# Edge path of the GNN kernel: second edge layer in plain fp32, one-hot tiles built on VectorE, all later PSUM seeds written by ScalarE

A Trainium2 kernel in raw Bass, reviewed for correctness before it was run.

## The reference

~~~python
import numpy as np
import jax
import jax.numpy as jnp
def _softmax(x, axis=-1):
    return jax.nn.softmax(x, axis=axis)
def _gelu(x):
    return jax.nn.gelu(x, approximate=True)
def _silu(x):
    return jax.nn.silu(x)
def _sigmoid(x):
    return jax.nn.sigmoid(x)
def _layernorm(x, axis=-1, eps=1e-05):
    m = jnp.mean(x, axis=axis, keepdims=True)
    v = jnp.var(x, axis=axis, keepdims=True)
    return (x - m) / jnp.sqrt(v + eps)
def _scatter_add(tgt, idx, src, axis=0):
    return tgt.at[idx].add(src)
def _segment_sum(src, seg, n):
    return jax.ops.segment_sum(src, seg, n)
kernel_name = 'mk_gnn_preln_d1_gnn_r8_3109e3'
def setup_inputs(seed: int=0):
    np.random.seed(seed)
    _w = jnp.asarray
    def _rec_inputs():
        import jax
        import jax.numpy as jnp
        _gk = jax.random.key(seed)
        x = -0.0003713 + 1 * jax.random.normal(jax.random.fold_in(_gk, 1), (6250, 256), jnp.float32)
        _s = jax.random.randint(jax.random.fold_in(_gk, 2), (100000,), 0, 6250, jnp.int32)
        _d = jax.random.randint(jax.random.fold_in(_gk, 3), (100000,), 0, 6250, jnp.int32)
        _loop = jnp.arange(6250, dtype=jnp.int32)
        src = jnp.concatenate([_s, _d, _loop])
        dst = jnp.concatenate([_d, _s, _loop])
        _o = jnp.argsort(dst, stable=True)
        src = src[_o]
        dst = dst[_o]
        edge_attr_65 = 0.000166551 + 1.00014 * jax.random.normal(jax.random.fold_in(_gk, 11), (206250, 65), jnp.float32)
        return (x, src, dst, edge_attr_65)
    x, src, dst, edge_attr_65 = _rec_inputs()
    def _L0_gnn_setup():
        import jax, jax.numpy as jnp
        import numpy as np
        N_NODES = 6250
        N_EDGES = 100000
        D = 256
        F_EDGE = 64
        LN_EPS = 1e-05
        key = jax.random.key(seed)
        ks = jax.random.split(key, 12)
        s = 0.05
        return {'x': jax.random.normal(ks[0], (N_NODES, D), jnp.float32), 'edge_index': jax.random.randint(ks[1], (2, N_EDGES), 0, N_NODES, jnp.int64), 'edge_attr': jax.random.normal(ks[2], (N_EDGES, F_EDGE + 1), jnp.float32), 'W_e1': jax.random.normal(ks[3], (D, F_EDGE), jnp.float32) * s, 'b_e1': jnp.zeros((D,), jnp.float32), 'W_e2': jax.random.normal(ks[4], (D, D), jnp.float32) * s, 'b_e2': jnp.zeros((D,), jnp.float32), 'W_le': jax.random.normal(ks[5], (D, D), jnp.float32) * s, 'b_le': jnp.zeros((D,), jnp.float32), 'W_g1': jax.random.normal(ks[6], (D, D), jnp.float32) * s, 'b_g1': jnp.zeros((D,), jnp.float32), 'ln_g': jnp.ones((D,), jnp.float32), 'ln_b': jnp.zeros((D,), jnp.float32), 'W_g2': jax.random.normal(ks[7], (D, D), jnp.float32) * s, 'b_g2': jnp.zeros((D,), jnp.float32)}
    _L0_gnn_all = _L0_gnn_setup()
    _L0_gnn_in = {k: v for k, v in _L0_gnn_all.items() if k in ('W_e1', 'b_e1', 'W_e2', 'b_e2', 'W_le', 'b_le', 'W_g1', 'b_g1', 'ln_g', 'ln_b', 'W_g2', 'b_g2')}
    del _L0_gnn_all
    return {'x': x, 'src': src, 'dst': dst, 'edge_attr_65': edge_attr_65, 'L0_gnn_W_e1': _L0_gnn_in['W_e1'], 'L0_gnn_b_e1': _L0_gnn_in['b_e1'], 'L0_gnn_W_e2': _L0_gnn_in['W_e2'], 'L0_gnn_b_e2': _L0_gnn_in['b_e2'], 'L0_gnn_W_le': _L0_gnn_in['W_le'], 'L0_gnn_b_le': _L0_gnn_in['b_le'], 'L0_gnn_W_g1': _L0_gnn_in['W_g1'], 'L0_gnn_b_g1': _L0_gnn_in['b_g1'], 'L0_gnn_ln_g': _L0_gnn_in['ln_g'], 'L0_gnn_ln_b': _L0_gnn_in['ln_b'], 'L0_gnn_W_g2': _L0_gnn_in['W_g2'], 'L0_gnn_b_g2': _L0_gnn_in['b_g2']}
def reference(x, src, dst, edge_attr_65, L0_gnn_W_e1, L0_gnn_b_e1, L0_gnn_W_e2, L0_gnn_b_e2, L0_gnn_W_le, L0_gnn_b_le, L0_gnn_W_g1, L0_gnn_b_g1, L0_gnn_ln_g, L0_gnn_ln_b, L0_gnn_W_g2, L0_gnn_b_g2):
    import jax
    import jax.numpy as jnp
    def _L0_gnn_ref(x, edge_index, edge_attr, W_e1, b_e1, W_e2, b_e2, W_le, b_le, W_g1, b_g1, ln_g, ln_b, W_g2, b_g2):
        import jax, jax.numpy as jnp
        import numpy as np
        N_NODES = 6250
        N_EDGES = 100000
        D = 256
        F_EDGE = 64
        LN_EPS = 1e-05
        polarity = jnp.clip(edge_attr[:, 0:1], 0.0, 1.0)
        raw = edge_attr[:, 1:]
        e = jax.nn.relu(raw @ W_e1.T + b_e1) @ W_e2.T + b_e2
        gated = e * (polarity + 0.01)
        edge_emb = gated @ W_le.T + b_le
        src, dst = (edge_index[0], edge_index[1])
        msg = jax.nn.relu(x[src] + edge_emb)
        aggr = jax.ops.segment_sum(msg, dst, num_segments=x.shape[0])
        h = (x + aggr) @ W_g1.T + b_g1
        mu = jnp.mean(h, axis=-1, keepdims=True)
        var = jnp.mean(jnp.square(h - mu), axis=-1, keepdims=True)
        hn = (h - mu) * jax.lax.rsqrt(var + LN_EPS) * ln_g + ln_b
        return jax.nn.relu(hn) @ W_g2.T + b_g2
    edge_index = jnp.stack([src, dst])
    h = jnp.maximum(_layernorm(x, axis=-1), 0.0)
    x = x + _L0_gnn_ref(h, edge_index, edge_attr_65, L0_gnn_W_e1, L0_gnn_b_e1, L0_gnn_W_e2, L0_gnn_b_e2, L0_gnn_W_le, L0_gnn_b_le, L0_gnn_W_g1, L0_gnn_b_g1, L0_gnn_ln_g, L0_gnn_ln_b, L0_gnn_W_g2, L0_gnn_b_g2)
    return x
_drawn_inputs = setup_inputs
def setup_inputs(seed=0):
    import zlib
    import numpy as np
    out = dict(_drawn_inputs(seed))
    spreads = {'L0_gnn_b_e1': (0.0, 2.0),
     'L0_gnn_b_e2': (0.0, 0.445),
     'L0_gnn_b_le': (0.0, 0.1),
     'L0_gnn_b_g1': (0.0, 2.0),
     'L0_gnn_ln_g': (1.0, 0.2),
     'L0_gnn_ln_b': (0.0, 0.1),
     'L0_gnn_b_g2': (0.0, 0.1)}
    factors = {'edge_attr_65': 4.079, 'L0_gnn_W_e1': 4.893}
    for name, (base, spread) in spreads.items():
        noise = np.random.default_rng([zlib.crc32(name.encode()), seed]).standard_normal(out[name].shape)
        drawn = base * np.exp(spread * noise) if base else spread * noise
        out[name] = jnp.asarray(drawn.astype(out[name].dtype))
    for name, factor in factors.items():
        out[name] = (out[name] * factor).astype(out[name].dtype)
    return out
~~~

## The kernel before

This version passed the check below.

Parts that the change does not touch are left out, as marked.

~~~python
import concourse.bass as bass
from concourse import mybir
from contextlib import ExitStack
F32 = mybir.dt.float32
F32R = mybir.dt.float32r
I32 = mybir.dt.int32
ALU = mybir.AluOpType
ACT = mybir.ActivationFunctionType
AX = mybir.AxisListType
N = 6250
E = 206250
D = 256
F = 64
EPS = 1e-05
P = 128
NT = 49
NP = NT * P
LAST = N - (NT - 1) * P
ST = 125
NS = E // ST
TILES = (E + P - 1) // P
FULL = E // P
TAIL = E - FULL * P
UNITS = TILES // 4
GU = 7
GROUPS = (UNITS + GU - 1) // GU
GE = GU * 4 * P
TOP = NP - P
NR = 3
NX = 4
NW = 1
LEAD = 3
NM = 4
FUSE = 7
SPLIT = 9
EDGES = 1
LATE = 8
FIRST = 8
ASIDE = 4
COUNT = 12
OWN = 9
HOLD = 2
NXT = 3
TILE_AFTER = {g: 6 * ((g - 3) // GU) + (g - 3) % GU for g in range(3, GROUPS) if (g - 3) % GU < GU - 1}
NEED = 8
NODE_GROUPS = [(4 * g, min(4, NT - 4 * g)) for g in range((NT + 3) // 4)]
def gnn(nc, x, src, dst, src_m, dst_m, pol_m, pol, first, attrT, W_e1T, b_e1, b_e1r, W_e2, b_e2, W_leT, b_le,
        W_g1T, b_g1, ln_g, ln_b, W_g2T, b_g2, out):
    ctx = ExitStack()
    with ctx:
        tables = nc.dram_tensor("gather_table", [NP, D], F32, kind="Internal").ap()
        aggd = nc.dram_tensor("aggregate_table", [NP + P, D], F32, kind="Internal").ap()
        def sb(name, shape, dt=F32, c=ctx):
            return c.enter_context(nc.sbuf_tensor(name, shape, dt))
        def sem(name, c=ctx):
            return c.enter_context(nc.semaphore(name))
        bank = [ctx.enter_context(nc.psum_tensor(f"bank{i}", [P, 512], F32)) for i in range(8)]
        ident = sb("ident", [P, P])
        ones = sb("ones", [P, P])
        iota = sb("iota", [P, P])
        aggT = sb("aggT", [P, 2, NP])
        w1 = sb("w1", [P, D])
        w1r = sb("w1r", [P, 2, D], F32R)
        wcr = sb("wcr", [P, 2, 2, D], F32R)
        c2r = sb("c2r", [P, D], F32R)
        g1r = sb("g1r", [P, D], F32R)
        g2r = sb("g2r", [P, D], F32R)
        onr = sb("onr", [P, P], F32R)
        eps = sb("eps", [P, 1])
        sidx = sb("sidx", [P, TILES], I32)
        slot = sb("slot", [P, TILES])
        gt = sb("gt", [P, TILES])
        base = sb("base", [P, GROUPS])
        base_i = sb("base_i", [1, GROUPS], I32)
        flag_i = sb("flag_i", [1, 1], I32)
        b1 = sb("b1", [P, 2])
        wc = sb("wc", [P, 2, D])
        c2 = sb("c2", [P, D])
        ble = sb("ble", [P, D])
        lng = sb("lng", [P, 2])
# ... lines 81 to 86 left out
        def setup(c):
# ... lines 88 to 135 left out
            def gpsimd(eng):
# ... lines 137 to 140 left out
                eng.memset(onr[:, :].bitcast(F32), 1.0).then_inc(s_m, 1)
                eng.memset(c2r[:, :].bitcast(F32), 0.0).then_inc(s_m, 1)
                eng.memset(g1r[:, :].bitcast(F32), 0.0).then_inc(s_m, 1)
                eng.memset(g2r[:, :].bitcast(F32), 0.0).then_inc(s_m, 1)
                eng.memset(w1r[:, 1, :].bitcast(F32), 0.0).then_inc(s_m, 1)
                eng.iota(iota_i[:, :], pattern=[[1, P]], base=0, channel_multiplier=0).then_inc(s_io, 1)
                eng.iota(need_i[:, :, :], pattern=[[6 * P, NEED], [P, GU]], base=0, channel_multiplier=0).then_inc(s_io, 1)
                eng.wait_ge(s_z, 3)
                eng.wait_ge(s_m, 6)
                eng.wait_ge(s_io, 2)
            def fuse(eng):
                eng.wait_ge(s_w, 16 * len(loads))
                for k in range(2):
                    for m in range(2):
                        eng.matmul(bank[0][:, D * k:D * k + D], we2[:, m, P * k:P * k + P], wle[:, m, :],
                                   start=(m == 0), stop=(m == 1))
                for m in range(2):
                    last = eng.matmul(bank[1][:, 0:D], be2[:, m:m + 1].broadcast_to([P, P]), wle[:, m, :],
                                      start=(m == 0), stop=(m == 1))
                last.then_inc(s_c, 1)
            def count_bad(eng):
                eng.wait_ge(s_bad, 1)
                eng.wait_ge(s_m, 6)
                eng.matmul(bank[6][0:1, D:D + 1], bad[:, 0:1], ones[:, 0:1], start=True, stop=True).then_inc(s_f, 1)
            n = [0]
            def link(eng, ins):
                n[0] += 1
                ins.then_inc(s_v, 1)
                eng.wait_ge(s_v, n[0])
            def vector(eng):
                eng.wait_ge(s_io, 2)
                eng.tensor_copy(iota[:, :], iota_i[:, :])
                yield
                eng.wait_ge(s_w, 16 * len(loads))
                eng.wait_ge(s_m, 6)
                eng.tensor_copy(w1r[0:F, 0, :], w1[0:F, :])
                eng.tensor_copy(w1r[F:P, 1, :], w1[F:P, :])
                eng.tensor_copy(w1r[0:1, 1, :], btmp[0:1, :])
                link(eng, eng.tensor_copy(btmr[32:33, :], btmp[32:33, :]))
                yield
                eng.tensor_tensor(w1r[F:P, 0, :], w1[F:P, :], w1r[F:P, 1, :].bitcast(F32), ALU.subtract)
                eng.tensor_tensor(w1r[32:33, 1, :], btmp[32:33, :], btmr[32:33, :].bitcast(F32),
                                  ALU.subtract).then_inc(s_wt, 1)
                yield
                eng.wait_ge(s_c, 1)
                eng.tensor_copy(wc[:, :, :], bank[0][:, :].rearrange("p (k n) -> p k n", k=2))
                link(eng, eng.tensor_copy(c2[:, :], bank[1][:, 0:D]))
                yield
                eng.tensor_copy(c2r[0:1, :], c2[0:1, :])
                link(eng, eng.tensor_copy(wcr[:, 0, :, :], wc[:, :, :]))
                eng.tensor_tensor(c2r[32:33, :], c2[0:1, :], c2r[0:1, :].bitcast(F32), ALU.subtract)
                eng.tensor_tensor(wcr[:, 1, :, :], wc[:, :, :], wcr[:, 0, :, :].bitcast(F32),
                                  ALU.subtract).then_inc(s_wt, 1)
                yield
            def slots_and_gates(eng):
                w = 4 * GU
                m = FULL // w
                sv = slot[:, 0:m * w].rearrange("p (g k) -> p g k", k=w)
                bv = base[:, 0:m].rearrange("p (g k) -> p g k", k=1).broadcast_to([P, m, w])
                eng.wait_ge(s_i, 16 * len(edges))
                eng.tensor_copy(base[:, :], first_i[:, :])
                link(eng, eng.tensor_copy(slot[:, :], dst_i[:, :]))
                link(eng, eng.tensor_scalar(base[:, :], base[:, :], float(TOP), None, ALU.min))
                yield
                eng.tensor_copy(base_i[:, :], base[0:1, :])
                eng.tensor_tensor(sv, bv, sv, ALU.subtract)
                eng.tensor_scalar(slot[:, m * w:TILES], slot[:, m * w:TILES], -1.0, base[:, m:m + 1],
                                  ALU.mult, ALU.add).then_inc(s_sl, 1)
                yield
                link(eng, eng.tensor_scalar(gt[:, :], gt[:, :], 0.0, 1.0, ALU.max, ALU.min))
                yield
                link(eng, eng.tensor_scalar(gt[:, :], gt[:, :], 0.01, None, ALU.add))
                yield
            def aside(eng):
                eng.memset(low2[:, :], 0.0)
                eng.tensor_copy(need[:, 3:GROUPS], need_i[:, :, :].rearrange("p a b -> p (a b)")[:, 0:GROUPS - 3])
                yield
                link(eng, eng.tensor_copy(g1r[0:1, :], bg1[:, :]))
                eng.tensor_tensor(g1r[32:33, :], bg1[:, :], g1r[0:1, :].bitcast(F32), ALU.subtract)
                yield
                link(eng, eng.tensor_copy(g2r[0:1, :], bg2[:, :]))
                eng.tensor_tensor(g2r[32:33, :], bg2[:, :], g2r[0:1, :].bitcast(F32), ALU.subtract).then_inc(s_gb, 1)
                yield
                eng.tensor_reduce(low2[:, 0:1], slot[:, 0:FULL], axis=AX.X, op=ALU.max)
# ... lines 225 to 235 left out
                link(eng, eng.tensor_scalar(low2[:, 1:4:2], low2[:, 1:4:2], float(1 - P), None, ALU.is_lt))
                eng.tensor_reduce(bad[:, 0:1], low2[:, :], axis=AX.X, op=ALU.max).then_inc(s_bad, 1)
                yield
            def flag(eng):
# ... lines 240 to 245 left out
        def nodes(c, tag, s_o1, s_o, again, cx):
# ... lines 247 to 249 left out
            G = len(NODE_GROUPS)
# ... lines 251 to 262 left out
            def loads(eng):
                for g, (t, n) in enumerate(NODE_GROUPS[:-1]):
                    eng.dma_start(x_sb[:, t:t + n, :],
                                  x[t * P:(t + n) * P, :].rearrange("(t p) d -> p t d", p=P)).then_inc(s_x[g], 16)
                    if g == 0:
                        eng.dma_start(ble[:, :], b_le[None, :].broadcast_to([P, D])).then_inc(s_bl, 16)
                eng.wait_ge(s_z, 1)
                eng.dma_start(x_sb[0:LAST, NT - 1, :], x[(NT - 1) * P:N, :]).then_inc(s_x[-1], 16)
            def stores(eng):
                for g, (t, n) in enumerate(NODE_GROUPS):
                    eng.wait_ge(s_hb, g + 1)
                    eng.dma_start(tables[t * P:(t + n) * P, :].rearrange("(t p) d -> p t d", p=P),
                                  x_sb[:, t:t + n, :]).then_inc(s_o1 if g < FIRST else s_o, 16)
                    yield g
            def vector(eng):
                eng.memset(x_sb[96:P, NT - 1, :], 0.0).then_inc(s_z, 1)
                def finish_group(g):
# ... lines 280 to 283 left out
                    eng.scalar_tensor_tensor(out=nb[:, t:t + n], in0=mv[:, t:t + n, 0], scalar=-1.0,
                                             in1=rs[:, t:t + n], op0=ALU.mult, op1=ALU.mult).then_inc(s_n, 1)
                for s in range(G + 1):
                    if s < G:
# ... lines 288 to 301 left out
            def scalar(eng):
# ... lines 303 to 309 left out
                def root(g):
                    t, n = NODE_GROUPS[g]
                    eng.wait_ge(s_ag, g + 1)
                    eng.activation(rs[:, t:t + n], mv[:, t:t + n, 1], ACT.Sqrt, bias=eps[:, 0:1]).then_inc(s_sq, 1)
                root(0)
                for g, (t, n) in enumerate(NODE_GROUPS):
# ... lines 316 to 318 left out
                    if g >= 2:
                        eng.wait_ge(s_hb, g - 1)
                        eng.wait_ge(s_t, g - 1)
                    for j in range(n):
# ... lines 323 to 332 left out
            def gpsimd(eng):
# ... lines 334 to 339 left out
                for g, (t, n) in enumerate(NODE_GROUPS):
                    eng.wait_ge(s_h, g + 1)
                    for j in range(n):
                        last = eng.tensor_tensor(x_sb[:, t + j, :], h[:, g % 2, j, :], ble[:, :], ALU.add)
                    last.then_inc(s_hb, 1)
                    yield g
            def tensor(eng):
# ... lines 347 to 389 left out
        def raw_low(eng, u):
            loaded(eng, u)
            eng.wait_ge(r_rh, u + 1)
            eng.tensor_tensor(rlo[F:P, u % NM, :], part(u)[F:P], rhi[F:P, u % NM, :].bitcast(F32),
                              ALU.subtract).then_inc(r_rl, 1)
        def nodes_again():
            with ExitStack() as c:
# ... lines 397 to 400 left out
                def _(eng):
                    eng.wait_ge(n_o, 16 * NT)
                    b["loads"](eng)
                    for _ in b["stores"](eng):
                        pass
                    eng.wait_ge(s_ob, 16 * len(NODE_GROUPS))
                @block.scalar
                def _(eng):
# ... lines 409 to 422 left out
                        pass
        def edge_path():
            with ExitStack() as c:
                a = setup(c)
                mhl = sb("mhl", [P, 2, 4, 2, D], F32R, c)
                mh = mhl[:, :, :, 0, :]
                ml = mhl[:, :, :, 1, :]
                with ExitStack() as cx:
                    b = nodes(c, "a", s_o1, s_oa, 0, cx)
                hh = sb("hh", [P, 2, 2, 512], F32R, c)
                hl = sb("hl", [P, 2, 2, 512], F32R, c)
                oh = sb("oh", [P, 3, 4, P], F32R, c)
                xt = sb("xt", [P, NXT, D], F32, c)
                sb("apart", [P, D], F32, c)
                agw = sb("agw", [P, 2, D], F32, c)
                hn = sb("hn", [P, 2, D], F32, c)
                rt = sb("rt", [P, 2, 2, P], F32, c)
                hx = sb("hx", [P, NX, 4, D], F32, c)
                away = b["h"][:, 1, :, :].rearrange("p (a b) (c d) -> p a (b c) d", a=2, c=2)
                r_hx = [sem(f"r_hx{i}", c) for i in range(4 * NX)]
                r_hh = sem("r_hh", c)
                r_hl = sem("r_hl", c)
                r_l2 = sem("r_l2", c)
                r_sd = sem("r_sd", c)
                r_t = sem("r_t", c)
                r_mh = sem("r_mh", c)
                r_ml = sem("r_ml", c)
                r_oh = sem("r_oh", c)
                r_aw = sem("r_aw", c)
                r_sg = sem("r_sg", c)
                r_ev = sem("r_ev", c)
                n_x = [sem(f"n_x{i}", c) for i in range(NXT)]
                n_up = sem("n_up", c)
                n_st = sem("n_st", c)
                n_ag = sem("n_ag", c)
                n_sq = sem("n_sq", c)
                n_rs = sem("n_rs", c)
                n_hn = sem("n_hn", c)
# ... lines 461 to 466 left out
                LA = [bank[0], bank[1]]
                LB = [bank[2], bank[3], bank[4], bank[5]]
                SG = [bank[6], bank[7]]
                def after(t):
                    return min(GU * (t // 6) + t % 6 + 3, GROUPS - 1)
                def home(t):
                    return LA[0] if t == NT - 1 else SG[after(t) % 2]
                def rows(t):
                    return LAST if t == NT - 1 else P
                def seeds(u):
                    return u - 1 + u // 2
                block = c.enter_context(nc.Block())
                @block.sync
                def _(eng):
                    def x_load(t):
                        if t >= NXT:
                            eng.wait_ge(n_o, 16 * (t - NXT + 1))
                        eng.dma_start(xt[0:rows(t), t % NXT, :], x[t * P:t * P + rows(t), :]).then_inc(n_x[t % NXT], 16)
                    def store(t):
                        eng.wait_ge(n_y, t + 1)
# ... lines 487 to 502 left out
                    done = 0
                    for n in range(NR, (UNITS + 1) // 2):
                        eng.wait_ge(r_rl, 2 * (n - NR) + 2)
                        load_raw(eng, n)
# ... lines 507 to 516 left out
                def _(eng):
# ... lines 518 to 521 left out
                    eng.wait_ge(s_o1, 16 * FIRST)
                    eng.wait_ge(s_oa, 16 * (len(NODE_GROUPS) - FIRST))
                    for u in range(UNITS):
                        if u >= NX and u % NW == 0:
                            eng.wait_ge(r_t, 2 * (u + NW - 1 - NX) + 2)
                        if u >= LEAD:
                            eng.wait_ge(r_l2, 2 * (u - LEAD) + 2)
                        for j in range(4):
                            t = 4 * u + j
# ... lines 531 to 534 left out
                def _(eng):
                    def hidden_high(u):
                        if u >= 2:
                            eng.wait_ge(r_l2, 2 * (u - 2) + 2)
                        for k in range(2):
                            eng.wait_ge(r_l1, 2 * u + k + 1)
                            eng.activation(hh[:, u % 2, k, :], LA[k][:, :], ACT.Relu).then_inc(r_hh, 1)
                    def seed(u):
                        eng.wait_ge(r_ml, 2 * (u - 2) + 2)
                        for q in range(u % 2, 2):
                            eng.copy(LB[(2 * u + q) % 4][:, :].rearrange("p (j n) -> p j n", j=2),
                                     c2[:, :].rearrange("p (a n) -> p a n", a=1).broadcast_to([P, 2, D])).then_inc(r_sd, 1)
                    def message_high(u, q):
                        if u >= 2:
                            eng.wait_ge(r_sg, u - 1)
                        eng.wait_ge(r_t, 2 * u + q + 1)
                        eng.activation(mh[:, u % 2, 2 * q:2 * q + 2, :],
                                       LB[(2 * u + q) % 4][:, :].rearrange("p (j n) -> p j n", j=2),
                                       ACT.Relu).then_inc(r_mh, 1)
                    def onehot(u):
                        if u >= 2:
                            eng.wait_ge(r_oh, u - 1)
                        for j in range(4):
                            t = 4 * u + j
                            last = eng.activation(away[:, u % 2, j, :], iota[:, :], ACT.Abs, bias=slot[:, t:t + 1])
                        last.then_inc(r_aw, 1)
                    def onehot_end(u):
                        eng.wait_ge(r_aw, u + 1)
                        if u >= 3:
                            eng.wait_ge(r_sg, u - 2)
                        eng.activation(oh[:, u % 3, :, :], away[:, u % 2, :, :], ACT.Relu, bias=1.0,
                                       scale=-1.0).then_inc(r_oh, 1)
                    def window_out(g):
                        eng.wait_ge(r_sg, min(GU * g + GU, UNITS))
                        if g >= 2:
                            eng.wait_ge(r_tr, g - 1)
                        eng.copy(agw[:, g % 2, :], SG[g % 2][:, 0:D]).then_inc(r_ev, 1)
                    def root(t):
                        eng.wait_ge(n_ag, t + 1)
                        eng.activation(rs[:, t:t + 1], mv[:, t:t + 1, 1], ACT.Sqrt, bias=eps[:, 0:1]).then_inc(n_sq, 1)
                    def lift(t):
                        eng.wait_ge(n_tu, t + 1)
# ... lines 577 to 580 left out
                        for k in range(2):
                            last = eng.activation(rt[:, t % 2, k, :], home(t)[:, D + k * P:D + k * P + P], ACT.Relu,
                                                  bias=lnb[:, k:k + 1], scale=lng[:, k:k + 1])
                        last.then_inc(n_rt, 1)
                    eng.wait_ge(b["s_id"], 1)
                    eng.activation(rs[:, NT - 1:NT], eps[:, :], ACT.Sqrt)
                    for g in b["scalar"](eng):
                        if g == SPLIT:
                            for u in range(2):
                                raw_high(eng, u)
                    eng.wait_ge(s_o1, 16 * FIRST)
                    hidden_high(0)
                    eng.wait_ge(s_sl, 1)
                    eng.wait_ge(b["s_hb"], len(NODE_GROUPS) - 1)
                    onehot(0)
                    onehot_end(0)
                    raw_high(eng, 2)
                    eng.wait_ge(s_wt, 2)
                    for u in range(UNITS):
                        if u + 1 < UNITS:
                            hidden_high(u + 1)
                        t = TILE_AFTER.get(u // GU - 1)
                        if u % GU == 6 and t is not None:
                            lift(t)
                        if u >= 1:
                            onehot_end(u)
                        if u + 3 < UNITS:
                            raw_high(eng, u + 3)
                        if u + 1 < UNITS:
                            onehot(u + 1)
                            if u >= 1:
                                seed(u + 1)
                        message_high(u, 0)
                        message_high(u, 1)
                        if u % GU == 0 and u >= GU:
                            window_out(u // GU - 1)
                        if u % GU == 4 and t is not None:
                            root(t)
                    root(NT - 3)
                    window_out(GROUPS - 1)
                    lift(NT - 3)
                    root(NT - 2)
                    root(NT - 1)
                    lift(NT - 2)
                    lift(NT - 1)
                @block.vector
                def _(eng):
                    def hidden_low(u):
                        if u >= 2:
                            eng.wait_ge(r_l2, 2 * (u - 2) + 2)
                        for k in range(2):
                            eng.wait_ge(r_hh, 2 * u + k + 1)
                            eng.scalar_tensor_tensor(out=hl[:, u % 2, k, :], in0=LA[k][:, :], scalar=0.0,
                                                     in1=hh[:, u % 2, k, :].bitcast(F32),
                                                     op0=ALU.max, op1=ALU.subtract).then_inc(r_hl, 1)
                    def total(u, q):
                        eng.wait_ge(r_l2, 2 * u + q + 1)
                        for j in range(2):
                            t = 4 * u + 2 * q + j
                            eng.wait_ge(r_hx[t % (4 * NX)], 16 * (t // (4 * NX) + 1))
                            b = LB[(2 * u + q) % 4][:, D * j:D * j + D]
                            last = eng.scalar_tensor_tensor(out=b, in0=b, scalar=gt[:, t:t + 1],
                                                            in1=hx[:, u % NX, 2 * q + j, :],
                                                            op0=ALU.mult, op1=ALU.add)
                        last.then_inc(r_t, 1)
                    def message_low(u):
                        if u >= 2:
                            eng.wait_ge(r_sg, u - 1)
                        for q in range(2):
                            eng.wait_ge(r_mh, 2 * u + q + 1)
                            eng.scalar_tensor_tensor(out=ml[:, u % 2, 2 * q:2 * q + 2, :],
                                                     in0=LB[(2 * u + q) % 4][:, :].rearrange("p (j n) -> p j n", j=2),
                                                     scalar=0.0,
                                                     in1=mh[:, u % 2, 2 * q:2 * q + 2, :].bitcast(F32),
                                                     op0=ALU.max, op1=ALU.subtract).then_inc(r_ml, 1)
                    def window_add(g):
                        b0 = eng.value_load(base_i[0:1, g:g + 1], min_val=0, max_val=TOP)
                        eng.wait_ge(r_tr, g + 1)
                        if g == 0:
                            eng.wait_ge(b["s_e"], len(NODE_GROUPS))
                        if g >= 1:
                            eng.wait_ge(r_ad, g)
# ... lines 663 to 674 left out
                    def norm(t):
# ... lines 676 to 678 left out
                        eng.tensor_scalar(hn[:, t % 2, :], home(t)[:, 0:D], mv[:, t, 0:1], rs[:, t:t + 1],
                                          ALU.subtract, ALU.mult).then_inc(n_hn, 1)
                    def finish(t):
                        eng.wait_ge(n_dn, t + 1)
# ... lines 683 to 690 left out
                            next(own)
                    for _ in own:
                        pass
                    raw_low(eng, 0)
                    raw_low(eng, 1)
                    own = a["edges"](eng)
                    next(own)
                    next(own)
                    aside = a["aside"](eng)
                    hidden_low(0)
                    for _ in own:
                        pass
                    raw_low(eng, 2)
                    for u in range(UNITS):
                        t = TILE_AFTER.get(u // GU - 1)
                        if u + 1 < UNITS:
                            hidden_low(u + 1)
                        if u % GU == 4 and t is not None:
                            stats(t)
                        if u % GU == 5 and t is not None:
                            norm(t)
                        total(u, 0)
                        if u % GU == 4 and t is not None:
                            moments(t)
                        total(u, 1)
                        if u % GU == 0 and u // GU - 2 in TILE_AFTER:
                            finish(TILE_AFTER[u // GU - 2])
                        message_low(u)
                        if u + 3 < UNITS:
                            raw_low(eng, u + 3)
                        if u % GU == 4 and t is not None:
                            invert(t)
                        if u % GU == 2 and u >= GU:
                            window_add(u // GU - 1)
                        if u >= ASIDE:
                            next(aside, None)
                        if u == COUNT + 1:
                            a["flag"](eng)
                    stats(NT - 3)
                    moments(NT - 3)
# ... lines 731 to 743 left out
                def _(eng):
                    c2w = c2r[:, :].rearrange("p (a n) -> p a n", a=1).broadcast_to([P, 2, D])
                    def first_layer(u):
                        if u < 3:
                            eng.wait_ge(r_rl, u + 1)
                        if u == 0:
                            eng.wait_ge(r_one, 1)
                            eng.wait_ge(s_wt, 1)
                        for k in range(2):
                            if u >= 1:
                                eng.wait_ge(r_hl, 2 * (u - 1) + k + 1)
                            eng.matmul(LA[k][:, :], w1r[:, 0, k * P:k * P + P], rhi[:, u % NM, :], start=True, stop=False)
                            eng.matmul(LA[k][:, :], w1r[:, 1, k * P:k * P + P], rlo[:, u % NM, :],
                                       start=False, stop=True).then_inc(r_l1, 1)
                    def second_layer(u):
                        eng.wait_ge(r_hl, 2 * u + 2)
                        if u == 0:
                            eng.wait_ge(s_wt, 2)
                        if u == 1:
                            eng.wait_ge(b["s_e"], len(NODE_GROUPS))
                        for q in range(2):
                            seeded = u >= 2 and (q == 1 or u % 2 == 0)
                            if seeded:
                                eng.wait_ge(r_sd, seeds(u) - 1 + q)
                            else:
                                eng.matmul(LB[(2 * u + q) % 4][:, :], onr[:, :], c2w, start=True, stop=False)
                            for j in range(2):
                                o = LB[(2 * u + q) % 4][:, D * j:D * j + D]
                                e0 = (2 * q + j) * P
                                for k in range(2):
                                    eng.matmul(o, hh[:, u % 2, k, e0:e0 + P], wcr[:, 0, k, :], start=False, stop=False,
                                               skip_group_check=seeded)
                                    eng.matmul(o, hh[:, u % 2, k, e0:e0 + P], wcr[:, 1, k, :], start=False, stop=False,
                                               skip_group_check=seeded)
                                    last = eng.matmul(o, hl[:, u % 2, k, e0:e0 + P], wcr[:, 0, k, :],
                                                      start=False, stop=(j == 1 and k == 1), skip_group_check=seeded)
                            last.then_inc(r_l2, 1)
                    def segment(u):
                        g = u // GU
                        eng.wait_ge(r_ml, 2 * u + 2)
                        if u % GU == 0 and g - 2 in TILE_AFTER:
                            eng.wait_ge(n_y, TILE_AFTER[g - 2] + 1)
                        elif u % GU == 0 and g >= 2:
                            eng.wait_ge(r_ad, g - 1)
                        if u == 2 * GU:
                            eng.wait_ge(s_fl, 1)
                        ends = u % GU == GU - 1 or u == UNITS - 1
                        for j in range(4):
                            for i in range(2):
                                last = eng.matmul(SG[g % 2][:, 0:D], oh[:, u % 3, j, :], mhl[:, u % 2, j, i, :],
                                                  start=(u % GU == 0 and j == 0 and i == 0), stop=(ends and j == 3 and i == 1))
                        last.then_inc(r_sg, 1)
                    def window_turn(g):
                        eng.wait_ge(r_ev, g + 1)
# ... lines 798 to 800 left out
                    def up(t, k):
                        if k == 0:
# ... lines 803 to 805 left out
                            eng.wait_ge(r_ad, after(t) + 1)
                            eng.matmul(home(t)[:, 0:D], onr[:, :], g1r[:, :], start=True, stop=False)
                        last = eng.matmul(home(t)[:, 0:D], aggT[:, k, t * P:t * P + P], wg1[:, k, :], start=False, stop=(k == 1))
                        if k == 1:
# ... lines 810 to 860 left out
        def general_path(tag):
            with ExitStack() as c:
# ... lines 863 to 890 left out
                with nc.Block() as block:
# ... lines 892 to 897 left out
                    def _(eng):
                        eng.memset(low[:, :], 1.0).then_inc(s1, 1)
                        eng.iota(tr_i[:, :], pattern=[[0, 1]], base=NP, channel_multiplier=1).then_inc(s2, 1)
                        eng.wait_ge(s1, 1)
                        eng.affine_select(out=low[:, :], in_=low[:, :], compare_op=ALU.is_gt, fill=0.0,
                                          base=0, pattern=[[-1, P]], channel_multiplier=1)
                    @block.sync
                    def _(eng):
                        eng.wait_ge(s0, 1)
                        for t in range(0, NT + 1, 2):
                            eng.dma_start(aggd[t * P:(t + 2) * P, :].rearrange("(t p) d -> p t d", p=P),
                                          zz[:, :, :]).then_inc(s3, 16)
                        eng.wait_ge(s3, 16 * len(range(0, NT + 1, 2)))
                sl = sem(f"s_l{tag}", c)
                sg = sem(f"s_ga{tag}", c)
# ... lines 913 to 921 left out
                with nc.Fori(0, NS) as i:
# ... lines 923 to 933 left out
                    with nc.Block() as block:
                        @block.sync
                        def _(eng):
                            e0 = i * ST
                            eng.dma_start(raw[:, :], attrT[1:1 + F, bass.ds(e0, ST)]).then_inc(sl, 16)
                            eng.dma_start(pl[:, :], pol[bass.ds(e0, ST)][:, None]).then_inc(sl, 16)
                            eng.dma_start(si[:, :], src[bass.ds(e0, ST)][:, None]).then_inc(sl, 16)
                            eng.dma_start(di[:, :], dst[bass.ds(e0, ST)][:, None]).then_inc(sl, 16)
                            eng.dma_start(dbi[:, :], dst[bass.ds(e0, ST)][None, :].broadcast_to([ST, ST])).then_inc(sl, 16)
                        @block.gpsimd
                        def _(eng):
# ... lines 945 to 953 left out
                        def _(eng):
# ... lines 955 to 959 left out
                            for k in range(2):
                                eng.matmul(bank[2][0:ST, 0:D], hid[:, k, :], wc[:, k, :], start=(k == 0), stop=False)
                            eng.matmul(bank[2][0:ST, 0:D], ones[0:1, 0:ST], c2[0:1, :], start=False, stop=True).then_inc(s_l2, 1)
                            eng.wait_ge(s_ms, 1)
                            eng.matmul(bank[3][0:ST, 0:D], eq[:, :], msr[:, :], start=True, stop=True).then_inc(s_sum, 1)
# ... lines 965 to 971 left out
                        def _(eng):
                            n = [0]
                            def link(ins):
                                n[0] += 1
                                ins.then_inc(s_v, 1)
# ... lines 977 to 991 left out
                            link(eng.scalar_tensor_tensor(out=msg[:, :], in0=bank[2][0:ST, 0:D], scalar=gate[:, 0:1],
                                                          in1=hx[:, :], op0=ALU.mult, op1=ALU.add))
                            eng.tensor_scalar(msr[:, :], msg[:, :], 0.0, None, ALU.max).then_inc(s_ms, 1)
                            eng.wait_ge(s_sum, 1)
                            eng.tensor_copy(ssum[:, :], bank[3][0:ST, 0:D]).then_inc(s_ss, 1)
# ... lines 997 to 1023 left out
        def node_update():
            with ExitStack() as c:
# ... lines 1026 to 1053 left out
                def _(eng):
                    for t in range(NT):
# ... lines 1056 to 1071 left out
                        eng.matmul(bank[2][:, 0:D], rt[:, 0, :], wg2[:, 0, :], start=False, stop=False)
                        eng.matmul(bank[2][:, 0:D], rt[:, 1, :], wg2[:, 1, :], start=False, stop=True).then_inc(u_dn, 1)
                @block.scalar
                def _(eng):
                    for t in range(NT):
                        eng.wait_ge(u_ag, t + 1)
                        eng.activation(rs[:, t:t + 1], mv[:, t:t + 1, 1], ACT.Sqrt, bias=eps[:, 0:1]).then_inc(u_sq, 1)
                        eng.wait_ge(u_tu, t + 1)
                        if t >= 1:
# ... lines 1081 to 1086 left out
                def _(eng):
                    for t in range(NT):
# ... lines 1089 to 1098 left out
                        eng.tensor_scalar(hn[:, :], bank[0][:, 0:D], mv[:, t, 0:1], rs[:, t:t + 1],
                                          ALU.subtract, ALU.mult).then_inc(u_hn, 1)
                        eng.wait_ge(u_dn, t + 1)
                        eng.wait_ge(u_x, 16 * (t + 1))
# ... lines 1103 to 1116 left out
def kernel(**inputs):
# ... lines 1118 to 1138 left out
    for name, a in data:
        a = _np.ascontiguousarray(a)
        arrays[f"in_{name}"] = a
        args.append(nc.dram_tensor(f"in_{name}", a.shape, _mybir.dt.from_np(a.dtype), kind="ExternalInput").ap())
    o = nc.dram_tensor("out_0", (N, D), _mybir.dt.float32, kind="ExternalOutput").ap()
# ... lines 1144 to 1147 left out
~~~

## The change

The second edge layer drops its float32r hi/lo split. ScalarE writes `hh` in plain fp32, and one fp32 product with `wc` replaces three products with `wcr` and `hl`, so VectorE's `hidden_low` pass goes away. The VectorE time this frees is spent on the one-hot tiles: `iota` is stored negated and one broadcast `is_equal` against `slot` replaces ScalarE's Abs and Relu passes. ScalarE, now lighter, seeds both halves of every unit from unit 2 on with `c2`, so TensorE only runs the constant matmul for units 0 and 1.

~~~diff
--- before.py
+++ after.py
@@ -60,9 +60,8 @@
         iota = sb("iota", [P, P])
         aggT = sb("aggT", [P, 2, NP])
         w1 = sb("w1", [P, D])
         w1r = sb("w1r", [P, 2, D], F32R)
-        wcr = sb("wcr", [P, 2, 2, D], F32R)
         c2r = sb("c2r", [P, D], F32R)
         g1r = sb("g1r", [P, D], F32R)
         g2r = sb("g2r", [P, D], F32R)
         onr = sb("onr", [P, P], F32R)
@@ -168,9 +167,9 @@
                 ins.then_inc(s_v, 1)
                 eng.wait_ge(s_v, n[0])
             def vector(eng):
                 eng.wait_ge(s_io, 2)
-                eng.tensor_copy(iota[:, :], iota_i[:, :])
+                eng.tensor_scalar(iota[:, :], iota_i[:, :], -1.0, None, ALU.mult)
                 yield
                 eng.wait_ge(s_w, 16 * len(loads))
                 eng.wait_ge(s_m, 6)
                 eng.tensor_copy(w1r[0:F, 0, :], w1[0:F, :])
@@ -185,12 +184,10 @@
                 eng.wait_ge(s_c, 1)
                 eng.tensor_copy(wc[:, :, :], bank[0][:, :].rearrange("p (k n) -> p k n", k=2))
                 link(eng, eng.tensor_copy(c2[:, :], bank[1][:, 0:D]))
                 yield
-                eng.tensor_copy(c2r[0:1, :], c2[0:1, :])
-                link(eng, eng.tensor_copy(wcr[:, 0, :, :], wc[:, :, :]))
-                eng.tensor_tensor(c2r[32:33, :], c2[0:1, :], c2r[0:1, :].bitcast(F32), ALU.subtract)
-                eng.tensor_tensor(wcr[:, 1, :, :], wc[:, :, :], wcr[:, 0, :, :].bitcast(F32),
+                link(eng, eng.tensor_copy(c2r[0:1, :], c2[0:1, :]))
+                eng.tensor_tensor(c2r[32:33, :], c2[0:1, :], c2r[0:1, :].bitcast(F32),
                                   ALU.subtract).then_inc(s_wt, 1)
                 yield
             def slots_and_gates(eng):
                 w = 4 * GU
@@ -428,28 +425,24 @@
                 mh = mhl[:, :, :, 0, :]
                 ml = mhl[:, :, :, 1, :]
                 with ExitStack() as cx:
                     b = nodes(c, "a", s_o1, s_oa, 0, cx)
-                hh = sb("hh", [P, 2, 2, 512], F32R, c)
-                hl = sb("hl", [P, 2, 2, 512], F32R, c)
+                hh = sb("hh", [P, 2, 2, 512], F32, c)
                 oh = sb("oh", [P, 3, 4, P], F32R, c)
                 xt = sb("xt", [P, NXT, D], F32, c)
                 sb("apart", [P, D], F32, c)
                 agw = sb("agw", [P, 2, D], F32, c)
                 hn = sb("hn", [P, 2, D], F32, c)
                 rt = sb("rt", [P, 2, 2, P], F32, c)
                 hx = sb("hx", [P, NX, 4, D], F32, c)
-                away = b["h"][:, 1, :, :].rearrange("p (a b) (c d) -> p a (b c) d", a=2, c=2)
                 r_hx = [sem(f"r_hx{i}", c) for i in range(4 * NX)]
                 r_hh = sem("r_hh", c)
-                r_hl = sem("r_hl", c)
                 r_l2 = sem("r_l2", c)
                 r_sd = sem("r_sd", c)
                 r_t = sem("r_t", c)
                 r_mh = sem("r_mh", c)
                 r_ml = sem("r_ml", c)
                 r_oh = sem("r_oh", c)
-                r_aw = sem("r_aw", c)
                 r_sg = sem("r_sg", c)
                 r_ev = sem("r_ev", c)
                 n_x = [sem(f"n_x{i}", c) for i in range(NXT)]
                 n_up = sem("n_up", c)
@@ -473,9 +466,9 @@
                     return LA[0] if t == NT - 1 else SG[after(t) % 2]
                 def rows(t):
                     return LAST if t == NT - 1 else P
                 def seeds(u):
-                    return u - 1 + u // 2
+                    return 2 * (u - 2)
                 block = c.enter_context(nc.Block())
                 @block.sync
                 def _(eng):
                     def x_load(t):
@@ -540,9 +533,9 @@
                             eng.wait_ge(r_l1, 2 * u + k + 1)
                             eng.activation(hh[:, u % 2, k, :], LA[k][:, :], ACT.Relu).then_inc(r_hh, 1)
                     def seed(u):
                         eng.wait_ge(r_ml, 2 * (u - 2) + 2)
-                        for q in range(u % 2, 2):
+                        for q in range(2):
                             eng.copy(LB[(2 * u + q) % 4][:, :].rearrange("p (j n) -> p j n", j=2),
                                      c2[:, :].rearrange("p (a n) -> p a n", a=1).broadcast_to([P, 2, D])).then_inc(r_sd, 1)
                     def message_high(u, q):
                         if u >= 2:
@@ -550,21 +543,8 @@
                         eng.wait_ge(r_t, 2 * u + q + 1)
                         eng.activation(mh[:, u % 2, 2 * q:2 * q + 2, :],
                                        LB[(2 * u + q) % 4][:, :].rearrange("p (j n) -> p j n", j=2),
                                        ACT.Relu).then_inc(r_mh, 1)
-                    def onehot(u):
-                        if u >= 2:
-                            eng.wait_ge(r_oh, u - 1)
-                        for j in range(4):
-                            t = 4 * u + j
-                            last = eng.activation(away[:, u % 2, j, :], iota[:, :], ACT.Abs, bias=slot[:, t:t + 1])
-                        last.then_inc(r_aw, 1)
-                    def onehot_end(u):
-                        eng.wait_ge(r_aw, u + 1)
-                        if u >= 3:
-                            eng.wait_ge(r_sg, u - 2)
-                        eng.activation(oh[:, u % 3, :, :], away[:, u % 2, :, :], ACT.Relu, bias=1.0,
-                                       scale=-1.0).then_inc(r_oh, 1)
                     def window_out(g):
                         eng.wait_ge(r_sg, min(GU * g + GU, UNITS))
                         if g >= 2:
                             eng.wait_ge(r_tr, g - 1)
@@ -589,28 +569,20 @@
                             for u in range(2):
                                 raw_high(eng, u)
                     eng.wait_ge(s_o1, 16 * FIRST)
                     hidden_high(0)
-                    eng.wait_ge(s_sl, 1)
-                    eng.wait_ge(b["s_hb"], len(NODE_GROUPS) - 1)
-                    onehot(0)
-                    onehot_end(0)
                     raw_high(eng, 2)
                     eng.wait_ge(s_wt, 2)
                     for u in range(UNITS):
                         if u + 1 < UNITS:
                             hidden_high(u + 1)
                         t = TILE_AFTER.get(u // GU - 1)
                         if u % GU == 6 and t is not None:
                             lift(t)
-                        if u >= 1:
-                            onehot_end(u)
                         if u + 3 < UNITS:
                             raw_high(eng, u + 3)
-                        if u + 1 < UNITS:
-                            onehot(u + 1)
-                            if u >= 1:
-                                seed(u + 1)
+                        if 1 <= u < UNITS - 1:
+                            seed(u + 1)
                         message_high(u, 0)
                         message_high(u, 1)
                         if u % GU == 0 and u >= GU:
                             window_out(u // GU - 1)
@@ -624,16 +596,15 @@
                     lift(NT - 2)
                     lift(NT - 1)
                 @block.vector
                 def _(eng):
-                    def hidden_low(u):
-                        if u >= 2:
-                            eng.wait_ge(r_l2, 2 * (u - 2) + 2)
-                        for k in range(2):
-                            eng.wait_ge(r_hh, 2 * u + k + 1)
-                            eng.scalar_tensor_tensor(out=hl[:, u % 2, k, :], in0=LA[k][:, :], scalar=0.0,
-                                                     in1=hh[:, u % 2, k, :].bitcast(F32),
-                                                     op0=ALU.max, op1=ALU.subtract).then_inc(r_hl, 1)
+                    def onehot(u):
+                        if u >= 3:
+                            eng.wait_ge(r_sg, u - 2)
+                        eng.tensor_tensor(oh[:, u % 3, :, :],
+                                          iota[:, :].rearrange("p (a n) -> p a n", a=1).broadcast_to([P, 4, P]),
+                                          slot[:, 4 * u:4 * u + 4].rearrange("p (j n) -> p j n", n=1).broadcast_to([P, 4, P]),
+                                          ALU.is_equal).then_inc(r_oh, 1)
                     def total(u, q):
                         eng.wait_ge(r_l2, 2 * u + q + 1)
                         for j in range(2):
                             t = 4 * u + 2 * q + j
@@ -696,16 +667,15 @@
                     own = a["edges"](eng)
                     next(own)
                     next(own)
                     aside = a["aside"](eng)
-                    hidden_low(0)
                     for _ in own:
                         pass
                     raw_low(eng, 2)
+                    eng.wait_ge(s_sl, 1)
+                    onehot(0)
                     for u in range(UNITS):
                         t = TILE_AFTER.get(u // GU - 1)
-                        if u + 1 < UNITS:
-                            hidden_low(u + 1)
                         if u % GU == 4 and t is not None:
                             stats(t)
                         if u % GU == 5 and t is not None:
                             norm(t)
@@ -717,8 +687,10 @@
                             finish(TILE_AFTER[u // GU - 2])
                         message_low(u)
                         if u + 3 < UNITS:
                             raw_low(eng, u + 3)
+                        if u + 1 < UNITS:
+                            onehot(u + 1)
                         if u % GU == 4 and t is not None:
                             invert(t)
                         if u % GU == 2 and u >= GU:
                             window_add(u // GU - 1)
@@ -750,33 +722,29 @@
                             eng.wait_ge(r_one, 1)
                             eng.wait_ge(s_wt, 1)
                         for k in range(2):
                             if u >= 1:
-                                eng.wait_ge(r_hl, 2 * (u - 1) + k + 1)
+                                eng.wait_ge(r_hh, 2 * (u - 1) + k + 1)
                             eng.matmul(LA[k][:, :], w1r[:, 0, k * P:k * P + P], rhi[:, u % NM, :], start=True, stop=False)
                             eng.matmul(LA[k][:, :], w1r[:, 1, k * P:k * P + P], rlo[:, u % NM, :],
                                        start=False, stop=True).then_inc(r_l1, 1)
                     def second_layer(u):
-                        eng.wait_ge(r_hl, 2 * u + 2)
+                        eng.wait_ge(r_hh, 2 * u + 2)
                         if u == 0:
                             eng.wait_ge(s_wt, 2)
                         if u == 1:
                             eng.wait_ge(b["s_e"], len(NODE_GROUPS))
                         for q in range(2):
-                            seeded = u >= 2 and (q == 1 or u % 2 == 0)
+                            seeded = u >= 2
                             if seeded:
-                                eng.wait_ge(r_sd, seeds(u) - 1 + q)
+                                eng.wait_ge(r_sd, seeds(u) + q + 1)
                             else:
                                 eng.matmul(LB[(2 * u + q) % 4][:, :], onr[:, :], c2w, start=True, stop=False)
                             for j in range(2):
                                 o = LB[(2 * u + q) % 4][:, D * j:D * j + D]
                                 e0 = (2 * q + j) * P
                                 for k in range(2):
-                                    eng.matmul(o, hh[:, u % 2, k, e0:e0 + P], wcr[:, 0, k, :], start=False, stop=False,
-                                               skip_group_check=seeded)
-                                    eng.matmul(o, hh[:, u % 2, k, e0:e0 + P], wcr[:, 1, k, :], start=False, stop=False,
-                                               skip_group_check=seeded)
-                                    last = eng.matmul(o, hl[:, u % 2, k, e0:e0 + P], wcr[:, 0, k, :],
+                                    last = eng.matmul(o, hh[:, u % 2, k, e0:e0 + P], wc[:, k, :],
                                                       start=False, stop=(j == 1 and k == 1), skip_group_check=seeded)
                             last.then_inc(r_l2, 1)
                     def segment(u):
                         g = u // GU
~~~

## The check

The check is the build for the chip, then a run in the instruction-level simulator with its race detector on. The run must end, and the outputs must be finite and agree with the reference within bounds. The ways it can end:

A. it passes
B. a data race: two accesses to the same memory (SBUF, PSUM or DRAM) that nothing orders, a PSUM bank conflict among them
C. a semaphore race: a wait that different increments can meet, or an increment or clear that is not ordered with a wait and can change what the wait sees
D. deadlock or hang: instructions wait on each other for ever, whether the build finds the cycle, the simulator stops, or the run times out
E. NaN or inf turns up in an output or on the way
F. wrong values: finite, but they differ from the reference by more than the check allows
G. a read of memory that was never written or still holds another tile's data, or an access out of bounds
H. the build refuses the kernel: no space, an operand or instruction that the hardware rules do not allow, or a check of the builder such as low-precision accumulation
I. the chip stops the program with an error

## The review, before the run

**Ordering that `r_hl` carried.** This place deserves the least trust.

`first_layer(u)` reads `rhi[:, u % NM, :]` and `rlo[:, u % NM, :]`, but waits for `r_rl` only under `if u < 3`. From u = 3 on, something else must order VectorE's `raw_low(u)` before TensorE's read.

- Before: the wait was `r_hl >= 2*(u-1)+k+1`, raised by `hidden_low(u-1)` at the start of VectorE trip u-2. `raw_low(u)` runs in trip u-3, so VectorE's program order covered it.
- After: the wait is `r_hh >= 2*(u-1)+k+1`, raised by ScalarE's `hidden_high(u-1)` in its trip u-2. This still covers `rhi`, because `raw_high(u)` is in ScalarE trip u-3.
- For `rlo`, ScalarE's newest knowledge of VectorE there is `r_t = 2*(u-3)+2`, from `message_high(u-3, 1)`. VectorE trip u-3 runs `total`, `message_low(u-3)`, then `raw_low(u)`, so that count precedes the write. `seed(u-2)` knows only `r_ml` of unit u-4.

What remains is TensorE's own `r_ml` wait. `segment(u-2)` ahead of `first_layer(u)` would close the gap; `segment(u-3)` would not, because `message_low(u-3)` comes just before `raw_low(u)`.

TensorE's loop is not shown. ScalarE runs `hidden_high(u+1)` before `message_high(u)`, and the old VectorE loop ran `hidden_low(u+1)` before `total(u, 0)`. This points to first(u+1), second(u), segment(u-1). In that order `first_layer(3)` follows only `segment(0)`: it knows `r_ml = 2` and `r_hh = 5`, and neither implies `r_rl = 4`. The write is probably early enough in time, but no semaphore orders it.

**Buffers over the freed node tile.** Tensors allocated after the `cx` block seem to reuse `x_sb`. The old sizes from `hh` through `rt` add to 32 KiB, which is groups 0 to 7 and so matches `FIRST = 8`. Without `hl`, `oh` falls on tiles 8–13 and `hx` on 24–39.
- `oh` is now first written by VectorE. `raw_low(eng, 2)` before it waits `r_rh >= 3`, which ScalarE raises after `wait_ge(s_o1, 16 * FIRST)`. Safe.
- `hx` is written after gpsimd waits for both `s_o1` and `s_oa`. Safe.

**One-hot.** `slot` holds base − dst and `iota` holds −n, so equality marks the same element as before. −0.0 equals 0.0. Both broadcasts follow patterns already in the file.
- `onehot(u)` waits `r_sg >= u-2`, which is `segment(u-3)`, the last reader of `oh[u % 3]`.
- `onehot(u)` precedes `message_low(u)` on VectorE, so `r_ml >= 2u+2` covers the read in `segment`.
- `onehot(0)` follows `s_sl`, so `slot` and `iota` are complete.

**Seeds.** `r_sd` rises twice per unit from u = 2. `2*(u-2)+q+1` gives 1 and 2 for unit 2, and the last seed is for unit 402. `seed(u)` waits for `r_ml` of unit u-2, the last user of the same two banks. Units 0 and 1 write all 512 columns of the four banks with `start=True`. The Trainium skill's PSUM page says ScalarE writes leave the written bits alone, so later matmuls add to the seed. Safe.

**`hh`, LA and `wc`.** `hidden_high(u)` waits for `r_l2` of unit u-2 before it rewrites `hh`. ScalarE is LA's only reader in the loop, so `r_hh` suffices for reuse. `wc` is copied before the linked `c2` copy and `s_wt` follows, so `wait_ge(s_wt, 2)` covers it. The number of links is unchanged.

**Deadlock.** `onehot(u+1)` waits `r_sg >= u-1`, already met by `message_low(u)`. For the extra `r_sd` wait of odd units, `seed`'s own wait is on unit u-2. No cycle found.

**Build and numerics.** Both operands of the new product are fp32, with N = 256. A float32r start followed by fp32 products already occurs in `up`. Plain fp32 does not loosen accuracy. An int32 input to `tensor_scalar` is a small build risk.

Chances: A 21%, B 69%, C 1%, D 2%, E 1%, F 2%, G 1%, H 3%, I 0%.

Forecast: B.

## The result

The version read memory that it had not written, or went out of bounds.

~~~text
RuntimeError: Attempt to read data for sbuf tensor rlo (id: 36) accessed memory that's partially uninitialized
~~~

## The repair

A later version passed the same check. Against the failing version:

~~~diff
--- before.py
+++ after.py
@@ -710,20 +710,19 @@
                         invert(t)
                         norm(t)
                     finish(NT - 3)
                     finish(NT - 2)
                     finish(NT - 1)
                 @block.tensor
                 def _(eng):
                     c2w = c2r[:, :].rearrange("p (a n) -> p a n", a=1).broadcast_to([P, 2, D])
                     def first_layer(u):
-                        if u < 3:
-                            eng.wait_ge(r_rl, u + 1)
+                        eng.wait_ge(r_rl, u + 1)
                         if u == 0:
                             eng.wait_ge(r_one, 1)
                             eng.wait_ge(s_wt, 1)
                         for k in range(2):
                             if u >= 1:
                                 eng.wait_ge(r_hh, 2 * (u - 1) + k + 1)
                             eng.matmul(LA[k][:, :], w1r[:, 0, k * P:k * P + P], rhi[:, u % NM, :], start=True, stop=False)
                             eng.matmul(LA[k][:, :], w1r[:, 1, k * P:k * P + P], rlo[:, u % NM, :],
                                        start=False, stop=True).then_inc(r_l1, 1)
~~~

## Why

`first_layer(u)` reads both `rhi[:, u % NM, :]` and `rlo[:, u % NM, :]`. Its direct wait for the writer of `rlo` stood under `if u < 3:` as `eng.wait_ge(r_rl, u + 1)`. From unit 3 on, the order came indirectly from `eng.wait_ge(r_hl, 2 * (u - 1) + k + 1)`.

**Before the change.** `r_hl` was raised by VectorE in `hidden_low`. VectorE trip 0 ran `raw_low(eng, u + 3)`, that is `raw_low(3)`, and trip 1 opened with `hidden_low(2)`. `first_layer(3)` waited for `r_hl >= 5`, which is the first half of `hidden_low(2)`. That instruction comes after `raw_low(3)` on the same engine.

**After the change.** The wait is `r_hh >= 5`, raised by `hidden_high(2)` on ScalarE in its trip 1. The newest VectorE event that ScalarE's own waits make sure of there is `r_t >= 2`, from `message_high(0, 1)` in trip 0. On VectorE, `total(0, 1)` is followed by `message_low(0)` and only then by `raw_low(3)`. So `r_hh = 5` can be reached before `raw_low(3)` has run.

**Why this message.** `NM = 4`, so units 0, 1 and 2 use slots 0, 1 and 2, each guarded by `r_rl`. Unit 3 is the first user of slot 3. `raw_low` writes only partitions `F:P`. If the other half is filled once at the start, as the unit-0 wait on `r_one` suggests, the slot was half written when TensorE read it. That fits "partially uninitialized" for `rlo`. A late `raw_low` for unit 4 or later would leave old written bytes in the slot, so such a read would not raise this message. The failing read therefore belongs to unit 3, by this count; the message names no unit.

**The repair.** It drops the condition, leaving `eng.wait_ge(r_rl, u + 1)` for every unit. `raw_low` raises `r_rl` by one per unit, in order: 0, 1 and 2 before the loop, then `u + 3` in trip u. A count of u + 1 therefore means that `raw_low(u)` has completed. This cures the missing order rather than silencing the check. It covers slot 3 and also all later units, where an early read would have taken the residual of unit u-4. The `r_hh` wait stays and still orders the reuse of the LA banks.

Nothing else differs between the failing and the passing version. The VectorE one-hot, the ScalarE seeds with `2 * (u - 2)`, the fp32 `hh` times `wc` product, the negated `iota` and the new layout of reused space all passed unchanged. None of them needed mending.

**Not settled.** TensorE's loop order is among the lines left out, so it is open whether `segment(0)` stood ahead of `first_layer(3)`. If it did, its `r_ml >= 2` narrowed the window without closing it, since `raw_low(3)` follows `message_low(0)`. The run stopped at the read, so it does not show whether the race detector would have reported the same pair, or whether later units came early too.

## On a chip

Yes, it could: by the code shown, nothing orders the read after the write, and the Trainium skill's architecture overview says that engines run independently unless a semaphore stands between them. If TensorE came first, unit 3 would multiply whatever bytes lay in the slot, and later units would use the residual of unit u-4, with wrong values. Whether TensorE would come first on a chip is not run.

## The review in hindsight

The review named the cause under its first heading: `rlo`, the lost `r_hl` order, the guard that ends at u = 3, and `first_layer(3)` as a place where nothing implies `r_rl = 4`. It chose another letter, B at 69%, and gave G 1%.

The step that went wrong is "The write is probably early enough in time, but no semaphore orders it." No time was worked out. After `message_high(0, 1)`, VectorE still has the second half of `message_low(0)` and then `raw_low(3)` to do. Once `first_layer(2)` has raised `r_l1` to 5, ScalarE needs only the first half of `hidden_high(2)` to release `r_hh = 5`. The lead of the write was therefore not to be taken for granted while the TensorE order was unknown.

The review also did not ask what slot 3 held. With `NM = 4` and the guard covering slots 0 to 2, the first unguarded read is also the first use of its slot. An early read there meets unwritten memory, which the simulator refuses at the read. That pointed to G for an early read and left B for a read that came late enough.

## What to carry to other kernels

When a wait moves from a semaphore of one engine to a semaphore of another, list everything the old engine did before that increment: each such read or write loses its order unless another wait covers it. A guard such as `if u < 3` on a direct wait can be a sign that later trips lean on a side effect of some other wait. Compare the guard's limit with the number of slots, because in the simulator an early read at a slot's first use can appear as an uninitialised read, while at a later use it finds the slot's earlier data.
